# A change to a kernel

A Trainium2 kernel in Tile for eight cores. Each change is traced through the code before it is run; then its result is given, and at the end why.

## The inputs

From the reference program:

~~~python
kernel_name = 'mk_xattn_seq_d1_seqx_r4_2e50fa'
_drawn_inputs = setup_float32
def setup_float32(seed: int=0):
    np.random.seed(seed)
    _w = jnp.asarray
    def _rec_inputs():
        import jax
        import jax.numpy as jnp
        _rk = jax.random.key(0)
        x = -0.000125 + 0.9999 * jax.random.normal(jax.random.fold_in(_rk, 1), (8, 512, 512), jnp.float32)
        _lenS = 512 - jax.random.randint(jax.random.fold_in(_rk, 7), (8,), 0, max(1, 512 // 4) + 1, jnp.int32)
        _lenS2 = 1601 - jax.random.randint(jax.random.fold_in(_rk, 8), (8,), 0, max(1, 1601 // 4) + 1, jnp.int32)
        _ctx_1024P = jax.random.normal(jax.random.fold_in(_rk, 11), (8, 16, 256), jnp.float32)
        _ctx_1024c = jax.random.dirichlet(jax.random.fold_in(_rk, 511), 0.3 * jnp.ones((16,), jnp.float32), (8, 1601))
        _ctx_1024t = jnp.einsum('bsk,bkd->bsd', _ctx_1024c, _ctx_1024P)
        _ctx_1024t = _ctx_1024t * jax.lax.rsqrt(jnp.mean(jnp.square(_ctx_1024t)) + 1e-12) * 0.953939
        ctx_1024 = 4.13588e-05 + 0.999923 * (_ctx_1024t + 0.3 * jax.random.normal(jax.random.fold_in(_rk, 611), (8, 1601, 256), jnp.float32))
        return (x, ctx_1024)
    x, ctx_1024 = _rec_inputs()
    def _L0_xattn_setup():
        import jax, jax.numpy as jnp
        import numpy as np
        EPS = 1e-06
        def _rmsnorm(x, w):
            var = jnp.mean(jnp.square(x), axis=-1, keepdims=True)
            return x * jax.lax.rsqrt(var + EPS) * w
        key = jax.random.key(0)
        ks = jax.random.split(key, 6)
        B, N, M = (4, 1024, 512)
        d_model, memory_dim = (512, 256)
        hidden_states = jax.random.normal(ks[0], (B, N, d_model), dtype=jnp.float32)
        memory = jax.random.normal(ks[1], (B, M, memory_dim), dtype=jnp.float32)
        W_mem = jax.random.normal(ks[2], (d_model, memory_dim), dtype=jnp.float32) / np.sqrt(memory_dim)
        W_gate = jax.random.normal(ks[3], (d_model, 2 * d_model), dtype=jnp.float32) / np.sqrt(2 * d_model)
        b_gate = jax.random.normal(ks[4], (d_model,), dtype=jnp.float32) * 0.01
        norm_w = jnp.ones((d_model,), dtype=jnp.float32)
        return {'hidden_states': hidden_states, 'memory': memory, 'W_mem': W_mem, 'W_gate': W_gate, 'b_gate': b_gate, 'norm_w': norm_w}
    _L0_xattn_all = _L0_xattn_setup()
    _L0_xattn_in = {k: v for k, v in _L0_xattn_all.items() if k in ('W_mem', 'W_gate', 'b_gate', 'norm_w')}
    del _L0_xattn_all
    return {'x': x, 'ctx_1024': ctx_1024, 'L0_xattn_W_mem': _L0_xattn_in['W_mem'], 'L0_xattn_W_gate': _L0_xattn_in['W_gate'], 'L0_xattn_b_gate': _L0_xattn_in['b_gate'], 'L0_xattn_norm_w': _L0_xattn_in['norm_w']}
def setup_float32(seed=0):
    import zlib
    import numpy as np
    out = dict(_drawn_inputs(seed))
    spreads = {'L0_xattn_norm_w': (1.0, 0.2)}
    factors = {'L0_xattn_b_gate': 51.813}
    for name, (base, spread) in spreads.items():
        noise = np.random.default_rng([zlib.crc32(name.encode()), seed]).standard_normal(out[name].shape)
        drawn = base * np.exp(spread * noise) if base else spread * noise
        out[name] = jnp.asarray(drawn.astype(out[name].dtype))
    for name, factor in factors.items():
        out[name] = (out[name] * factor).astype(out[name].dtype)
    return out
def setup_inputs():
    return {k: jnp.asarray(v).astype(jnp.bfloat16) for k, v in setup_float32(0).items()}
~~~

## The kernel

This version passes the check below.

~~~python
import math
from concourse import bass, mybir
from concourse.libnrt import PhysicalAddress, get_dma_mask_from_physical
from concourse.masks import make_identity
from concourse.replica_groups import logical_to_physical_core_id
BF = mybir.dt.bfloat16
F32 = mybir.dt.float32
I32 = mybir.dt.int32
ACT = mybir.ActivationFunctionType
ALU = mybir.AluOpType
AX = mybir.AxisListType
ENG = mybir.EngineType
CORES = ("core_a", "core_b", "hbm")
N, D, M, E = 512, 512, 1601, 256
NJ, TAIL = 13, 65
SCALE = 1.0 / math.sqrt(D)
WARM = 17
LO_SAFE, HI_SAFE = 1e-20, 1e20
def input_shard_spec():
    return {
        "x": (CORES, None, None),
        "ctx_1024": (CORES, None, None),
        "L0_xattn_W_gate": (CORES, None),
    }
def kernel(tc, ins, outs):
    nc = tc.nc
    x, ctx = ins["x"], ins["ctx_1024"]
    w_mem, w_gate = ins["L0_xattn_W_mem"], ins["L0_xattn_W_gate"]
    b_gate, norm_w = ins["L0_xattn_b_gate"], ins["L0_xattn_norm_w"]
    out = outs[0]
    rows_of = lambda j: 128 if j < 12 else TAIL
    with (
        tc.sbuf_pool(name="sb", bufs=1) as sb,
        tc.sbuf_pool(name="wk", bufs=2) as wk,
        tc.psum_pool(name="ps", bufs=1) as ps,
    ):
        nbuf = {"w": 3, "g": 3, "mc": 2}
        def bank(tag, dt=F32):
            return ps.tile([128, 512 if dt is F32 else 1024], dt, name="bank_" + tag, tag=tag, bufs=nbuf[tag])
        ident = sb.tile([128, 128], BF, name="ident")
        xn = sb.tile([128, 4, 512], BF, name="xn")
        wm = sb.tile([128, 4, 256], BF, name="wm")
        cx = sb.tile([128, NJ, 256], BF, name="cx")
        wgs = sb.tile([64, 1024], BF, name="wgs")
        bb = sb.tile([128, 512], BF, name="bb")
        top = sb.tile([128, 128], BF, name="top")
        top1 = sb.tile([128, 128], BF, name="top1")
        nw = sb.tile([128, 512], BF, name="nw")
        ones = sb.tile([128, 128], BF, name="ones")
        xT = sb.tile([128, 4, 512], BF, name="xT")
        qT = sb.tile([128, 2, 512], BF, name="qT")
        cT = sb.tile([128, NJ, 2, 128], BF, name="cT")
        pT = sb.tile([128, NJ, 512], BF, name="pT")
        wms = sb.tile([64, 256], BF, name="wms")
        wg2T = sb.tile([128, 4, 64], BF, name="wg2T")
        mine = sb.tile([128, 8, 64], BF, name="mine")
        every = sb.tile([128, 8, 8, 64], BF, name="every")
        y = sb.tile([128, 4, 512], BF, name="y")
        land = sb.tile([128, 4, 8, 512], BF, name="land")
        xr = x[0].rearrange("(p j) d -> p j d", j=4)
        cbody = ctx[0, 0:1536, :].rearrange("(p j) e -> p j e", j=12)
        def load_c(eng, k):
            eng.dma_start(out=cx[:, 4 * k : 4 * k + 4, :], in_=cbody[:, 4 * k : 4 * k + 4, :])
        nc.sync.dma_start(out=xn[:, 0:2, 0:256], in_=xr[:, 0:2, 0:256])
        nc.scalar.dma_start(out=xn[:, 2:4, 0:256], in_=xr[:, 2:4, 0:256])
        nc.sync.dma_start(out=xn[:, :, 256:512], in_=xr[:, :, 256:512])
        nc.scalar.dma_start(out=wm[:], in_=w_mem[:, :].rearrange("(c p) e -> p c e", p=128))
        load_c(nc.sync, 0)
        nc.sync.dma_start(out=wgs[:], in_=w_gate[:, :])
        load_c(nc.sync, 1)
        load_c(nc.sync, 2)
        nc.sync.dma_start(out=cx[0:TAIL, 12, :], in_=ctx[0, 1536:1601, :])
        pid = nc.sync.partition_id()
        nc.sync.dma_start(out=wms[:], in_=w_mem[bass.ds(pid * 64, 64), :])
        def row(ap):
            return ap.rearrange("(o d) -> o d", o=1).broadcast_to([128, 512])
        nc.sync.dma_start(out=bb[:], in_=row(b_gate[:]))
        nc.sync.dma_start(out=nw[:], in_=row(norm_w[:]))
        nc.scalar.preload_act_table_set("exp_and_others")
        cc_cm = tc.collective(
            replica_groups=[list(range(8))], shared_outs=[every[:], land[:]], sems=17
        )
        with cc_cm as cc, tc.manual_schedule(engines={ENG.PE, ENG.DVE, ENG.Activation, ENG.SP}):
            nc.vector.memset(ones[:], 1.0)
            nc.vector.memset(top[:], 0.0)
            for i in range(3):
                nc.vector.memset(top[32 * i : 32 * i + 1, :], 1.0)
            nc.vector.memset(top1[:], 0.0)
            nc.vector.memset(top1[0:1, :], 1.0)
            make_identity(nc, ident[:])
            mhalf = sb.tile([128, 1], F32, name="mhalf")
            nc.gpsimd.memset(mhalf[:], -0.5)
            def tr(dst, src, n=128):
                nc.tensor.transpose(dst, src, ident[0:n, 0:n])
            def flat(ap):
                return ap.rearrange("p a b -> p (a b)")
            pd = bank("w")
            for i in range(WARM):
                nc.tensor.matmul(pd[:, 0:128], ones[:], ones[:], start=True, stop=True)
            def x_T(h):
                cs = (2 * h, 2 * h + 1)
                px = [bank("w", BF), bank("g", BF)]
                for js in ((0, 1), (2, 3)):
                    for c, p in zip(cs, px):
                        for j in js:
                            tr(p[:, j * 128 : j * 128 + 128], xn[:, j, c * 128 : (c + 1) * 128])
                nc.vector.tensor_copy(xT[:, cs[0], :], px[0][:, 0:512])
                nc.scalar.copy(xT[:, cs[1], :], px[1][:, 0:512])
            pq = [bank("mc"), bank("mc")]
            def proj(c, e):
                nc.tensor.matmul(
                    pq[e][:], wm[:, c, e * 128 : (e + 1) * 128], xT[:, c, :], start=c == 0, stop=c == 3
                )
            def ctx_T(k, tag):
                js = list(range(4 * k, min(4 * k + 4, NJ)))
                pc = bank(tag, BF)
                for i, j in enumerate(js):
                    r = rows_of(j)
                    for e in range(2):
                        o = i * 256 + e * 128
                        tr(pc[:, o : o + r], cx[0:r, j, e * 128 : (e + 1) * 128], r)
                return pc
            def ctx_ev(k, pc, lo=0, hi=1024):
                if k < 3:
                    dst = cT[:, 4 * k : 4 * k + 4, :, :].rearrange("p a b c -> p (a b c)")
                    nc.vector.tensor_copy(dst[:, lo:hi], pc[:, lo:hi])
                else:
                    nc.vector.tensor_copy(
                        cT[:, 12, :, 0:TAIL],
                        pc[:, 0:256].rearrange("p (e m) -> p e m", e=2)[:, :, 0:TAIL],
                    )
            x_T(0)
            x_T(1)
            for c in range(2):
                for e in range(2):
                    proj(c, e)
            pc = ctx_T(0, "w")
            ctx_ev(0, pc)
            for c in range(2, 4):
                for e in range(2):
                    proj(c, e)
            nc.vector.tensor_copy(qT[:, 0, :], pq[0][:])
            nc.scalar.copy(qT[:, 1, :], pq[1][:])
            pg = bank("g", BF)
            for f in range(8):
                tr(pg[:, f * 64 : f * 64 + 64], wgs[:, f * 128 : (f + 1) * 128], 64)
            for e in range(2):
                tr(pg[:, 512 + e * 64 : 576 + e * 64], wms[:, e * 128 : (e + 1) * 128], 64)
            nc.scalar.copy(flat(wg2T[:]), pg[:, 256:512])
            nc.vector.tensor_copy(flat(mine[:, 0:4, :]), pg[:, 0:256])
            nc.vector.tensor_scalar(flat(mine[:, 6:8, :]), pg[:, 512:640], 0.5, None, op0=ALU.mult)
            pc1 = ctx_T(1, "g")
            def score(j):
                r = rows_of(j)
                sc = bank("mc" if j % 5 in (1, 3) else "w")
                for e in range(2):
                    nc.tensor.matmul(
                        sc[0:r, :], cT[:, j, e, 0:r], qT[:, e, :], start=e == 0, stop=e == 1
                    )
                nc.scalar.activation(pT[0:r, j, :], sc[0:r, :], ACT.Exp, scale=SCALE)
            psum = sb.tile([128, 512], F32, name="psum")
            head = sb.tile([128, 512], BF, name="head")
            pairs = {}
            def add_pair(j):
                pairs[j] = wk.tile([128, 512], BF, name="pair")
                nc.vector.tensor_add(pairs[j][:], pT[:, j, :], pT[:, j + 1, :])
            def add_sum(j, dst=psum):
                if j == 0:
                    nc.vector.tensor_add(psum[:], pT[:, 0, :], pT[:, 1, :])
                else:
                    nc.vector.tensor_add(dst[:], psum[:], pairs[j][:])
            score(0)
            pgg = bank("g")
            for e in range(2):
                for c in range(4):
                    nc.tensor.matmul(
                        pgg[:, e * 64 : e * 64 + 64],
                        wm[:, c, e * 128 : (e + 1) * 128],
                        wg2T[:, c, :],
                        start=c == 0,
                        stop=c == 3,
                    )
            nc.vector.tensor_copy(flat(mine[:, 4:6, :]), pgg[:, 0:128])
            ctx_ev(1, pc1)
            inc = cc.remote_dma_broadcast_einops(
                every[:], mine[:], remote_sem=cc.sems[16], repeat="R p f o -> S p R f o"
            )
            cc.wait_inc(cc.sems[16], inc, acquire=[every[:]])
            score(1)
            score(2)
            add_sum(0)
            score(3)
            add_pair(2)
            score(4)
            ctx_ev(2, ctx_T(2, "g"))
            add_sum(2)
            score(5)
            add_pair(4)
            score(6)
            score(7)
            ctx_ev(3, ctx_T(3, "g"))
            add_sum(4)
            add_pair(6)
            score(8)
            add_sum(6, head)
            score(9)
            add_pair(8)
            score(10)
            score(11)
            add_pair(10)
            score(12)
            good = sb.tile([128, 8], BF, name="good")
            rc = sb.tile([128, 4], F32, name="rc")
            diag = sb.tile([128, 512], BF, name="diag")
            rden = sb.tile([128, 512], F32, name="rden")
            flag = sb.tile([1, 1], I32, name="flag")
            def query_sums(den, rows):
                for j in range(4):
                    for i, p in enumerate(rows):
                        nc.tensor.matmul(
                            den[:, j : j + 1],
                            p[:, j * 128 : (j + 1) * 128],
                            ones[0 : p.shape[0], 0:1],
                            start=i == 0,
                            stop=i == len(rows) - 1,
                        )
                return den[:, 0:4]
            def denominators():
                den = query_sums(bank("mc"), [head[:], pairs[8][:], pairs[10][:], pT[0:TAIL, 12, :]])
                nc.vector.tensor_scalar(good[:, 0:4], den, LO_SAFE, None, op0=ALU.is_ge)
                nc.vector.tensor_scalar(good[:, 4:8], den, HI_SAFE, None, op0=ALU.is_lt)
                nc.vector.reciprocal(rc[:], den)
            def judge():
                n_good = bank("mc")
                nc.tensor.matmul(n_good[:, 0:8], ones[:], good[:], start=True, stop=True)
                nc.vector.tensor_reduce(flag[:], n_good[0:1, 0:8], axis=AX.X, op=ALU.min)
            def spread():
                for j in range(4):
                    nc.vector.tensor_scalar(
                        diag[:, j * 128 : (j + 1) * 128], ident[:], rc[:, j : j + 1], None, op0=ALU.mult
                    )
            def spread_out():
                rb = bank("mc")
                nc.tensor.matmul(rb[:], ones[:], diag[:], start=True, stop=True)
                nc.scalar.copy(rden[:], rb[:])
            def shifted_softmax(safe):
                with tc.If(safe < 128):
                    for j in range(4):
                        mx = wk.tile([128, 4], F32, name="mx")
                        nm = wk.tile([128, 1], F32, name="nm")
                        for step in range(2):
                            for k in range(4):
                                n = 512 if k < 3 else TAIL
                                s = bank("w")
                                for e in range(2):
                                    keys = cT[:, 4 * k : 4 * k + 4, e, :] if k < 3 else cT[:, 12, e, 0:TAIL]
                                    dst = s[:, 0:n]
                                    if k < 3:
                                        dst = dst.rearrange("p (a b) -> p a b", a=4)
                                    nc.tensor.matmul(
                                        dst,
                                        qT[:, e, j * 128 : (j + 1) * 128],
                                        keys,
                                        start=e == 0,
                                        stop=e == 1,
                                    )
                                if step == 0:
                                    nc.vector.tensor_reduce(mx[:, k : k + 1], s[:, 0:n], axis=AX.X, op=ALU.max)
                                    continue
                                p = wk.tile([128, 512], BF, name="p")
                                nc.scalar.activation(p[:, 0:n], s[:, 0:n], ACT.Exp, scale=SCALE, bias=nm[:])
                                pp = bank("w", BF)
                                for i in range(4 if k < 3 else 1):
                                    r = rows_of(4 * k + i)
                                    tr(pp[0:r, i * 128 : (i + 1) * 128], p[:, i * 128 : i * 128 + r])
                                    nc.vector.tensor_copy(
                                        pT[0:r, 4 * k + i, j * 128 : (j + 1) * 128],
                                        pp[0:r, i * 128 : (i + 1) * 128],
                                    )
                            if step == 0:
                                m = wk.tile([128, 1], F32, name="m")
                                nc.vector.tensor_reduce(m[:], mx[:], axis=AX.X, op=ALU.max)
                                nc.vector.tensor_scalar(nm[:], m[:], -SCALE, None, op0=ALU.mult)
                    nc.vector.reciprocal(
                        rc[:], query_sums(bank("w"), [pT[0 : rows_of(m), m, :] for m in range(NJ)])
                    )
            g, av, anT, an, mc, t, u, f = {}, {}, {}, {}, {}, {}, {}, {}
            ss, rs, fn = {}, {}, {}
            def parts(j):
                return [(0, 512)] if j < 3 else [(0, 256), (256, 512)]
            def gate_x(j, steps=range(5), half=None):
                for a, b in parts(j) if half is None else parts(j)[half : half + 1]:
                    if 0 in steps:
                        g[j, a] = bank("g")
                        if j == 3:
                            nc.tensor.matmul(g[j, a][:, 0 : b - a], top1[:], bb[:, a:b], start=True, stop=False)
                    gv = g[j, a][:, 0 : b - a].rearrange("p (r o) -> p r o", o=64)
                    for c in range(4):
                        if c + 1 in steps:
                            nc.tensor.matmul(
                                gv,
                                xT[:, c, j * 128 : (j + 1) * 128],
                                every[:, a // 64 : b // 64, c, :],
                                start=j < 2 and c == 0,
                                stop=False,
                            )
            def add_bias(*js):
                for i, j in enumerate(js):
                    r = slice(32 * i, 32 * i + 32)
                    nc.tensor.matmul(g[j, 0][:], top[r, :], bb[r, :], start=j == 2, stop=False)
            def attend(j, a, b):
                for i in range(a, b):
                    e, m = divmod(i, NJ)
                    if m == 0:
                        if e == 0:
                            anT[j] = wk.tile([128, 2, 128], BF, name="anT")
                        if e == 0 or j == 3:
                            av[j, e] = bank("w")
                        else:
                            av[j, e] = av[j, 0]
                    o = 0 if j == 3 else e * 128
                    r = rows_of(m)
                    nc.tensor.matmul(
                        av[j, e][:, o : o + 128],
                        cx[0:r, m, e * 128 : (e + 1) * 128],
                        pT[0:r, m, j * 128 : (j + 1) * 128],
                        start=m == 0,
                        stop=m == NJ - 1,
                    )
            def norm(j, e=None):
                rd = rden[:, j * 128 : (j + 1) * 128]
                if e is None:
                    nc.vector.tensor_mul(
                        anT[j][:],
                        av[j, 0][:, 0:256].rearrange("p (e q) -> p e q", e=2),
                        rd.rearrange("p (o q) -> p o q", o=1).broadcast_to([128, 2, 128]),
                    )
                else:
                    nc.vector.tensor_mul(anT[j][:, e, :], av[j, e][:, 0:128], rd)
            def gate_g(j, a=0, b=512):
                gv = g[j, a][:, 0 : b - a].rearrange("p (r o) -> p r o", o=64)
                for e in range(2):
                    nc.tensor.matmul(
                        gv, anT[j][:, e, :], every[:, a // 64 : b // 64, 4 + e, :], start=False, stop=e == 1
                    )
            def mem(j, a=0, b=512):
                mc[j, a] = bank("mc" if a == 0 else "w")
                mv = mc[j, a][:, 0 : b - a].rearrange("p (r o) -> p r o", o=64)
                for e in range(2):
                    nc.tensor.matmul(
                        mv, anT[j][:, e, :], every[:, a // 64 : b // 64, 6 + e, :], start=e == 0, stop=e == 1
                    )
            def tanh(j, a=0, b=512):
                if a == 0:
                    t[j] = wk.tile([128, 512], BF, name="t")
                src = g[j, a][:, 0 : b - a]
                nc.scalar.activation(t[j][:, a:b], src, ACT.Tanh, scale=0.5)
            def gated(j, a=0, b=512):
                if a == 0:
                    u[j] = wk.tile([128, 512], BF, name="u")
                nc.vector.scalar_tensor_tensor(
                    u[j][:, a:b], t[j][:, a:b], 1.0, mc[j, a][:, 0 : b - a], op0=ALU.add, op1=ALU.mult
                )
            def fuse(j, a=0, b=512):
                if a == 0:
                    f[j] = wk.tile([128, 512], BF, name="f")
                    ss[j] = wk.tile([128, 2], F32, name="ss")
                nc.vector.tensor_add(f[j][:, a:b], u[j][:, a:b], xn[:, j, a:b])
            def square(j, a=0, b=512):
                sq = wk.tile([128, 512], BF, name="sq")
                i = a // 256
                nc.scalar.activation(
                    sq[:, a:b], f[j][:, a:b], ACT.Square, scale=1.0 / math.sqrt(D), accum_out=ss[j][:, i : i + 1]
                )
            def mean_sq(j, a=0, b=512, eps=1e-6):
                sq = wk.tile([128, 512], BF, name="sq")
                i = a // 256
                nc.vector.tensor_tensor_reduce(
                    out=sq[:, a:b], in0=f[j][:, a:b], in1=f[j][:, a:b], scale=1.0 / D,
                    scalar=eps, op0=ALU.mult, op1=ALU.add, accum_out=ss[j][:, i : i + 1],
                )
            def powr(j):
                rs[j] = wk.tile([128, 1], F32, name="rs")
                nc.gpsimd.tensor_tensor(rs[j][:], ss[j][:, 0:1], mhalf[:], op=ALU.pow)
            def rsq(j):
                rs[j] = wk.tile([128, 1], F32, name="rs")
                ve = wk.tile([128, 1], F32, name="ve")
                nc.gpsimd.tensor_scalar(ve[:], ss[j][:, 0:1], 1e-6, None, op0=ALU.add)
                nc.gpsimd.tensor_tensor(rs[j][:], ve[:], mhalf[:], op=ALU.pow)
            def weighted(j, a=0, b=512):
                if a == 0:
                    fn[j] = wk.tile([128, 512], BF, name="fn")
                nc.vector.tensor_mul(fn[j][:, a:b], f[j][:, a:b], nw[:, a:b])
            def scaled(j, a=0, b=512):
                nc.vector.tensor_scalar(y[:, j, a:b], fn[j][:, a:b], rs[j][:], None, op0=ALU.mult)
            o = out[:, :, :].rearrange("r (p j) d -> p j r d", j=4)
            groups = [
                [[1], [2, 3], [4, 5], [6, 7]],
                [[1, 2, 3], [4, 5], [6, 7]],
                [[1, 2, 3], [4, 5], [6, 7]],
                [[1], [2], [3], [4, 5], [6], [7]],
            ]
            def sem_of(j, part):
                return cc.sems[sum(len(g) for g in groups[:j]) + part]
            def send(j):
                for arm in tc.SwitchCoreId([ENG.Pool, ENG.SP], n=256):
                    rank = arm.logical % 8
                    base = arm.logical - rank
                    par = arm.node_id_4 & 1
                    phys = [logical_to_physical_core_id(base + r, par, trn_type="TRN2") for r in range(8)]
                    masks = [get_dma_mask_from_physical(p, phys[0]) for p in phys]
                    if rank == 0:
                        if j == 0:
                            cc.wait_entry_barrier(synchronizes=[land[:]])
                        def own():
                            nc.sync.dma_start(out=o[:, j, 0, :], in_=y[:, j, :])
                        def theirs(i, part):
                            ranks = groups[i][part]
                            r0, r1 = ranks[0], ranks[-1] + 1
                            cc.wait_inc(
                                sem_of(i, part),
                                sum(bin(masks[r]).count("1") for r in ranks),
                                acquire=[land[:, i, r0:r1, :]],
                            )
                            nc.sync.dma_start(out=o[:, i, r0:r1, :], in_=land[:, i, r0:r1, :])
                        own()
                        if j == 3:
                            theirs(2, 2)
                        for part in range(2 if j == 2 else len(groups[j])):
                            theirs(j, part)
                    else:
                        pa = PhysicalAddress.from_phys(phys[0])
                        (part,) = [i for i, ranks in enumerate(groups[j]) if rank in ranks]
                        cc.remote_dma(
                            land[:, j, rank, :],
                            y[:, j, :],
                            remote_sem=sem_of(j, part),
                            pid=pa.pnc,
                            routing_id=pa.rid,
                            dma_engine_mask=masks[rank],
                        )
            gate_x(0, (0, 1, 2, 3))
            denominators()
            gate_x(0, (4,))
            gate_x(1, (0, 1))
            judge()
            gate_x(1, (2, 3, 4))
            safe = nc.values_load(
                flag[:],
                engines={ENG.PE, ENG.DVE, ENG.Activation},
                min_val=0,
                max_val=128,
                skip_runtime_bounds_check_because="a count of 128 flags, only compared, never an address",
            )
            shifted_softmax(safe)
            spread()
            attend(0, 0, 11)
            spread_out()
            attend(0, 11, 26)
            norm(0)
            gate_x(2, (0,))
            add_bias(0, 1, 2)
            attend(1, 0, 5)
            gate_g(0)
            tanh(0)
            mem(0)
            gated(0)
            attend(1, 5, 26)
            fuse(0)
            norm(1)
            square(0)
            rsq(0)
            weighted(0)
            attend(2, 0, 11)
            gate_g(1)
            tanh(1)
            mem(1)
            scaled(0)
            send(0)
            gated(1)
            fuse(1)
            square(1)
            rsq(1)
            attend(2, 11, 26)
            norm(2)
            weighted(1)
            gate_x(2, (1, 2, 3, 4))
            gate_g(2)
            tanh(2)
            mem(2)
            scaled(1)
            send(1)
            gated(2)
            attend(3, 0, 26)
            norm(3, 0)
            fuse(2)
            mean_sq(2)
            norm(3, 1)
            weighted(2)
            powr(2)
            gate_x(3, half=0)
            gate_x(3, (0, 1, 2), half=1)
            scaled(2)
            send(2)
            gate_g(3, 0, 256)
            tanh(3, 0, 256)
            mem(3, 0, 256)
            gate_x(3, (3, 4), half=1)
            gate_g(3, 256, 512)
            tanh(3, 256, 512)
            nc.scalar.preload_act_table_set("sqrt_and_others")
            mem(3, 256, 512)
            gated(3, 0, 256)
            fuse(3, 0, 256)
            mean_sq(3, 0, 256)
            gated(3, 256, 512)
            fuse(3, 256, 512)
            mean_sq(3, 256, 512, 0.0)
            rt = wk.tile([128, 1], F32, name="rt")
            nc.scalar.activation(rt[:], ss[3][:, 1:2], ACT.Sqrt, bias=ss[3][:, 0:1])
            weighted(3, 0, 512)
            rs[3] = wk.tile([128, 1], F32, name="rs")
            nc.vector.reciprocal(rs[3][:], rt[:])
            scaled(3, 0, 512)
            send(3)
~~~

## The check

Each version is built for the chip and then run in the instruction-level simulator with its race detector on. The run must end, and the outputs must be finite and agree with the reference within bounds. A version can fail by a data race, a semaphore race, a deadlock, NaN or inf, wrong values, a read of memory that it has not written, or a refusal by the build. The simulator fills memory that was never written with NaN and refuses most reads of bytes that still belong to an earlier tile. Tile gives a tile its slot at its first write; tiles of one tag take their slots in the order in which the code first writes them, while other ready work may be reordered; a deadlock over slots is found when the kernel is built.

## Change 1, to the kernel above

~~~diff
--- before.py
+++ after.py
@@ -78,7 +78,7 @@
         nc.sync.dma_start(out=nw[:], in_=row(norm_w[:]))
         nc.scalar.preload_act_table_set("exp_and_others")
         cc_cm = tc.collective(
-            replica_groups=[list(range(8))], shared_outs=[every[:], land[:]], sems=17
+            replica_groups=[list(range(8))], shared_outs=[every[:], land[:]], sems=19
         )
         with cc_cm as cc, tc.manual_schedule(engines={ENG.PE, ENG.DVE, ENG.Activation, ENG.SP}):
             nc.vector.memset(ones[:], 1.0)
@@ -183,9 +183,9 @@
             nc.vector.tensor_copy(flat(mine[:, 4:6, :]), pgg[:, 0:128])
             ctx_ev(1, pc1)
             inc = cc.remote_dma_broadcast_einops(
-                every[:], mine[:], remote_sem=cc.sems[16], repeat="R p f o -> S p R f o"
+                every[:], mine[:], remote_sem=cc.sems[18], repeat="R p f o -> S p R f o"
             )
-            cc.wait_inc(cc.sems[16], inc, acquire=[every[:]])
+            cc.wait_inc(cc.sems[18], inc, acquire=[every[:]])
             score(1)
             score(2)
             add_sum(0)
@@ -396,8 +396,8 @@
             o = out[:, :, :].rearrange("r (p j) d -> p j r d", j=4)
             groups = [
                 [[1], [2, 3], [4, 5], [6, 7]],
-                [[1, 2, 3], [4, 5], [6, 7]],
-                [[1, 2, 3], [4, 5], [6, 7]],
+                [[1], [2, 3], [4, 5], [6, 7]],
+                [[1], [2, 3], [4, 5], [6, 7]],
                 [[1], [2], [3], [4, 5], [6], [7]],
             ]
             def sem_of(j, part):
@@ -425,8 +425,8 @@
                             nc.sync.dma_start(out=o[:, i, r0:r1, :], in_=land[:, i, r0:r1, :])
                         own()
                         if j == 3:
-                            theirs(2, 2)
-                        for part in range(2 if j == 2 else len(groups[j])):
+                            theirs(2, len(groups[2]) - 1)
+                        for part in range(len(groups[j]) - (j == 2)):
                             theirs(j, part)
                     else:
                         pa = PhysicalAddress.from_phys(phys[0])
@@ -512,8 +512,8 @@
             mem(3, 256, 512)
             gated(3, 0, 256)
             fuse(3, 0, 256)
+            gated(3, 256, 512)
             mean_sq(3, 0, 256)
-            gated(3, 256, 512)
             fuse(3, 256, 512)
             mean_sq(3, 256, 512, 0.0)
             rt = wk.tile([128, 1], F32, name="rt")
~~~

### Trace

1. The diff, in order.
   - `sems=17` becomes `sems=19` in `tc.collective`: the number of collective semaphores.
   - The broadcast's `remote_sem` and its `wait_inc` move from `cc.sems[16]` to `cc.sems[18]`; the buffers `every` and `mine` are unchanged.
   - `groups[1]` and `groups[2]` go from three parts to four: `[1, 2, 3]` splits into `[1]` and `[2, 3]`. This touches `land`, `out` and the semaphore indices from `sem_of`.
   - In `send`, the deferred part `theirs(2, 2)` becomes `theirs(2, len(groups[2]) - 1)`, and the loop bound becomes `len(groups[j]) - (j == 2)`.
   - `gated(3, 256, 512)` moves ahead of `mean_sq(3, 0, 256)`: DVE order, tags `u` and `sq`, and PSUM tile `mc[3, 256]`.

2. Semaphore numbering. `sem_of(j, part)` is `cc.sems[sum(len(g) for g in groups[:j]) + part]`. The lengths before were 4, 3, 3, 6, a sum of 16, so indices 0 to 15 served the sends and 16 served the broadcast. The lengths now are 4, 4, 4, 6, a sum of 18. The bases are 0, 4, 8 and 12: j=0 uses 0..3, j=1 uses 4..7, j=2 uses 8..11, j=3 uses 12..17. The broadcast uses 18, and `sems=19` gives indices 0..18. No index is shared and none is out of range. Both the increment and the wait of the broadcast name 18, so the two ends agree.

3. Is the count of 19 too many for the chip? The Trainium skill's overview gives 256 hardware semaphores per NeuronCore. Tile's own logical processors take 27, and 19 more stays below the 256 on the core, of which some are reserved. What else the runtime reserves is not printed, but two extra semaphores are a small growth. No limit shown is reached.

4. Sender and receiver for j=1. A nonzero rank runs `(part,) = [i for i, ranks in enumerate(groups[j]) if rank in ranks]`. Rank 1 gets part 0, semaphore 4; ranks 2 and 3 get part 1, semaphore 5; ranks 4 and 5 get part 2, semaphore 6; ranks 6 and 7 get part 3, semaphore 7. Each rank appears in exactly one list, so the one-element unpacking succeeds. Rank 0 is never in a list and takes the other arm.
   On rank 0 `theirs(1, part)` runs for part in range(4 - False) = 0..3. Part 0 has `ranks=[1]`, r0=1, r1=2, and waits for the bit count of `masks[1]`. Part 1 has r0=2, r1=4 and waits for the bits of `masks[2]` plus `masks[3]`. The expected increment remains the sum over the ranks that target that semaphore. Each semaphore is met only by its full sum, so no partial arrival can satisfy it.

5. j=2. The loop runs `range(4 - True)` = 0..2, parts [1], [2,3], [4,5], semaphores 8, 9, 10. `send(3)` then issues `theirs(2, 3)`: ranks [6, 7], semaphore 11, `land[:, 2, 6:8, :]`. Parts 0..2 and 3 cover 1..7 once, so every slice of `o[:, 2, ...]` is written. For j=0 and j=3 the bound is `4 - 0` and `6 - 0`, as before. Could a boolean subtraction be a problem? `len(...) - (j == 2)` is an ordinary Python integer.

6. Does the acquired range cover the DMA's source? `acquire=[land[:, i, r0:r1, :]]` and `in_=land[:, i, r0:r1, :]` use the same bounds, and the writers fill `land[:, j, rank, :]` on rank 0. For i=1, part 0 acquires 1:2 and part 1 acquires 2:4; the two do not overlap. Every DMA destination `o[:, i, r0:r1, :]` is disjoint from the others, and `own()` takes index 0.

7. Can the extra waits on SP hang? Order on rank 0: own(1), waits 4, 5, 6, 7, then own(2), waits 8, 9, 10, then own(3), wait 11, waits 12..17. Ranks 1..7 send after their own `y` is ready and wait on nothing from rank 0 other than the entry barrier that rank 0 takes at j=0. In rank 0's send arms `wait_entry_barrier` is issued once, before the first own DMA and the first wait. Splitting one wait into two earlier-or-equal waits adds no dependence of a sender on rank 0. `y` has a separate slice for each j. No cycle forms through the SP queue. The added DMAs are plain 128-partition stores, with a contiguous last dim of 512 elements, and carry few descriptors.

8. The DVE move. The order before was gated(3,0), fuse(3,0), mean_sq(3,0), gated(3,256), fuse(3,256), mean_sq(3,256). Now `gated(3, 256, 512)` precedes `mean_sq(3, 0, 256)`. It writes `u[3][:, 256:512]`; `u[3]` was created by `gated(3, 0, 256)` with `a == 0`, which is still earlier. It reads `t[3][:, 256:512]`, written by `tanh(3, 256, 512)` into the `t[3]` created by `tanh(3, 0, 256)`, both earlier, and `mc[3, 256]`, created and written by `mem(3, 256, 512)`, also earlier. All reads have their writer before them.

9. Does the move disturb slots? `gated` with `a=256` makes no tile. `mean_sq` makes `sq` tiles, bufs 2; the sequence of `sq` first writes stays (0), (1), (2), (3, 0), (3, 256). `f[3]` and `ss[3]` come from `fuse(3, 0, 256)`, before both. The `sq` tiles have no later readers, so their reuse waits only on finished writes. Order of first writes per tag is unchanged.

10. Could DVE and PE or ACT meet in a PSUM bank there? `mc[3, 256]` is tag "w", another bank than `mc[3, 0]`, tag "mc". `gated(3, 256, 512)` waits for the PE's `mem` through Tile's semaphore, and no later first write of "w" follows, so nothing waits on an earlier release. `tanh(3, 256)` reads `g[3, 256]`, tag "g". On the PSUM page the Trainium skill forbids two engines in one bank and quadrant at once; these are separate tiles, each with one reader at this point.

11. Does the queue now block on something later? `gated(3, 256, 512)` needs `mem(3, 256)` on PE and `tanh(3, 256)` on ACT. Neither depends on `mean_sq(3, 0, 256)`: the ACT Sqrt does, but comes after both in the code. `preload_act_table_set` sits between the tanh and the Sqrt on ACT and waits on no DVE result. No cycle arises. In `mean_sq(3, 0, 256)` the eps and `ss[3][:, 0:1]` are as before, and the Sqrt still takes bias from `ss[3][:, 0:1]`, input from `ss[3][:, 1:2]`. Values are unchanged.

12. Weighing. Semaphore indices are disjoint and in range, each send part is matched by one wait with the right sum, coverage of ranks is full, and the DVE move keeps writers before readers. The riskiest new access is rank 0's read of `land[:, 2, 6:8, :]` by the deferred part; it is closed by `theirs(2, len(groups[2]) - 1)` naming part 3, semaphore 11, the same part that ranks 6 and 7 compute. The forecast is a pass.

Verdict before the run: it passes the check (chance of passing: 93 in 100).

### Result

The version passed the check.

## Why change 1 passed

A near version failed with a semaphore race:

~~~text
concourse.bass_interp.WorkerRaceCondition: Worker process crashed during simulation: 1 (exit code 1)
Worker 1 raised bass_rust.SemaphoreRace: core 6 (I-2402) increments semaphore 117:collective_16_88 from 16 to 24 and is ordered neither after PE's earlier waits for it nor after every update those waits counted: on hardware it may be what one of them saw instead.
~~~

From that version to this one:

~~~diff
--- before.py
+++ after.py
@@ -184,7 +184,7 @@
             ctx_ev(1, pc1)
             inc = cc.remote_dma_broadcast_einops(
-                every[:], mine[:], remote_sem=cc.sems[16], repeat="R p f o -> S p R f o"
+                every[:], mine[:], remote_sem=cc.sems[18], repeat="R p f o -> S p R f o"
             )
-            cc.wait_inc(cc.sems[16], inc, acquire=[every[:]])
+            cc.wait_inc(cc.sems[18], inc, acquire=[every[:]])
             score(1)
             score(2)
@@ -426,6 +426,6 @@
                         own()
                         if j == 3:
-                            theirs(2, 2)
-                        for part in range(2 if j == 2 else len(groups[j])):
+                            theirs(2, len(groups[2]) - 1)
+                        for part in range(len(groups[j]) - (j == 2)):
                             theirs(j, part)
                     else:
~~~

The tightest place is the semaphore numbering. `sem_of` indexes `cc.sems` by the summed lengths of `groups`. Those lengths are now 4, 4, 4 and 6, so the sends use 0 to 17. The broadcast must take 18, and `sems=19` supplies it: `remote_sem=cc.sems[18]`, with the matching `cc.wait_inc(cc.sems[18], inc, acquire=[every[:]])`.

The near version kept `cc.sems[16]`. With these groups, `sem_of(3, 4)` is 12 + 4 = 16, the slot of `[6]`, rank 6's last send. The message fits: core 6 raises `collective_16_88` from 16 to 24. Sixteen is the total of the eight pushes of 2; the other 8 is the count of rank 6's send, the only other use of slot 16. PE's earlier waits are those of rank 0's matmuls that read `every`, which `acquire=` holds for the broadcast count; the reads of `land` that wait on slot 16 are on SP. Nothing orders rank 6's send after those waits, or after every push they counted, so it could stand in for a push still missing. The message does not name the send, but in the near version core 6 raises rank 0's slot 16 only by its broadcast push of 2 and by this send.

The rule, from the message: another core's increment that the earlier waits on its semaphore did not count must be ordered after those waits, or after every update those waits counted. In the kernel before the change the lengths 4, 3, 3 and 6 sum to 16, so sends stopped at 15 and `cc.sems[16]` belonged to the broadcast alone. The second hunk mends a separate fault that the message does not report: the near version never stored part 3 of j = 2, the rows of ranks 6 and 7.

On a chip. No chip run of this version is shown, and a pass in the simulator leaves that open.

The trace in hindsight. The forecast was right. Step 2 decided it: it recounted the bases 0, 4, 8 and 12, placed the last group's sends at 12 to 17, and found 18 used only by the broadcast at both ends. The near run confirms that a shared slot 16 is fatal. One sentence of step 7 is false: the sends of ranks 1 to 7 also depend on rank 0's broadcast push, because their `y` is computed from `every`. Rank 0 makes that push before any of its stores, so no cycle follows. Step 12 calls the read of `land[:, 2, 6:8, :]` new, but the kernel before the change made it too, as `theirs(2, 2)`; only its semaphore is new. Step 3 left open what the runtime reserves; the build accepted 19. The result also settles, for the simulator, the moved `gated(3, 256, 512)` of steps 8 to 11.

To carry over. When a list whose lengths number semaphores grows, recompute the highest index in use and check that every semaphore named by a constant lies outside that range, on both the sending line and the waiting line.
